# Hand-over between the second routing half and the expert phase: normalisation and transpose copy-out shared with the Vector engine, weight splits started earlier, filler matmuls on the Tensor engine

A Trainium2 kernel in raw Bass, reviewed for correctness before it was run.

## The reference

~~~python
import numpy as np
import jax
import jax.numpy as jnp
def _softmax(x, axis=-1):
    return jax.nn.softmax(x, axis=axis)
def _gelu(x):
    return jax.nn.gelu(x, approximate=True)
def _silu(x):
    return jax.nn.silu(x)
def _sigmoid(x):
    return jax.nn.sigmoid(x)
def _layernorm(x, axis=-1, eps=1e-05):
    m = jnp.mean(x, axis=axis, keepdims=True)
    v = jnp.var(x, axis=axis, keepdims=True)
    return (x - m) / jnp.sqrt(v + eps)
def _scatter_add(tgt, idx, src, axis=0):
    return tgt.at[idx].add(src)
def _segment_sum(src, seg, n):
    return jax.ops.segment_sum(src, seg, n)
kernel_name = 'mk_flamingo_gated_d1_seqx_r8_a998d9'
def setup_inputs(seed: int=0):
    np.random.seed(seed)
    _w = jnp.asarray
    def _rec_inputs():
        import jax
        import jax.numpy as jnp
        _rk = jax.random.key(seed)
        x = 4.136e-05 + 0.9999 * jax.random.normal(jax.random.fold_in(_rk, 1), (4, 256, 256), jnp.float32)
        _lenS = 256 - jax.random.randint(jax.random.fold_in(_rk, 7), (4,), 0, max(1, 256 // 4) + 1, jnp.int32)
        _lenS2 = 256 - jax.random.randint(jax.random.fold_in(_rk, 8), (4,), 0, max(1, 256 // 4) + 1, jnp.int32)
        _ctx_1024P = jax.random.normal(jax.random.fold_in(_rk, 11), (4, 16, 128), jnp.float32)
        _ctx_1024c = jax.random.dirichlet(jax.random.fold_in(_rk, 511), 0.3 * jnp.ones((16,), jnp.float32), (4, 256))
        _ctx_1024t = jnp.einsum('bsk,bkd->bsd', _ctx_1024c, _ctx_1024P)
        _ctx_1024t = _ctx_1024t * jax.lax.rsqrt(jnp.mean(jnp.square(_ctx_1024t)) + 1e-12) * 0.953939
        ctx_1024 = -0.000292821 + 1.00034 * (_ctx_1024t + 0.3 * jax.random.normal(jax.random.fold_in(_rk, 611), (4, 256, 128), jnp.float32))
        _g = jax.random.normal(jax.random.fold_in(_rk, 9001), (2, 1), jnp.float32)
        _g = jnp.sign(_g) * jnp.maximum(jnp.abs(_g), 1.0) + (_g == 0) * 1.0
        g_xattn = _g[0]
        g_ffn = _g[1]
        return (x, ctx_1024, g_xattn, g_ffn)
    x, ctx_1024, g_xattn, g_ffn = _rec_inputs()
    def _L0_xattn_setup():
        import jax, jax.numpy as jnp
        import numpy as np
        import math
        B, L, DM = (2, 256, 128)
        DS, DC, EXP = (16, 4, 2)
        DI = EXP * DM
        DR = math.ceil(DM / 16)
        DT_MIN, DT_MAX, DT_FLOOR = (0.001, 0.1, 0.0001)
        def _ssm_forward(hidden_states, z, in_proj_w, conv_w, conv_b, x_proj_w, dt_proj_w, dt_proj_b, A_log, D):
            b = hidden_states.shape[0]
            x = jnp.einsum('ed,bld->bel', in_proj_w, hidden_states)
            xp = jnp.pad(x, ((0, 0), (0, 0), (DC - 1, 0)))
            xc = jax.lax.conv_general_dilated(xp, conv_w[:, None, :], window_strides=(1,), padding='VALID', dimension_numbers=('NCH', 'OIH', 'NCH'), feature_group_count=DI)
            u = jax.nn.silu(xc + conv_b[None, :, None])
            x_dbl = jnp.einsum('ke,bel->bkl', x_proj_w, u)
            dt_lo = x_dbl[:, :DR]
            Bm = x_dbl[:, DR:DR + DS]
            Cm = x_dbl[:, DR + DS:]
            delta = jax.nn.softplus(jnp.einsum('er,brl->bel', dt_proj_w, dt_lo) + dt_proj_b[None, :, None])
            A = -jnp.exp(A_log)
            def step(state, xs):
                d_t, B_t, C_t, u_t = xs
                dA = jnp.exp(d_t[..., None] * A)
                state = state * dA + (d_t * u_t)[..., None] * B_t[:, None, :]
                y_t = jnp.einsum('ben,bn->be', state, C_t)
                return (state, y_t)
            xs = (jnp.moveaxis(delta, -1, 0), jnp.moveaxis(Bm, -1, 0), jnp.moveaxis(Cm, -1, 0), jnp.moveaxis(u, -1, 0))
            state0 = jnp.zeros((b, DI, DS), delta.dtype)
            _, ys = jax.lax.scan(step, state0, xs)
            y = jnp.moveaxis(ys, 0, -1)
            y = y + D[None, :, None] * u
            y = y * jax.nn.silu(z)
            return jnp.swapaxes(y, 1, 2)
        key = jax.random.key(seed)
        ks = jax.random.split(key, 8)
        hidden_states = jax.random.normal(ks[0], (B, L, DM), jnp.float32)
        z = jax.random.normal(ks[1], (B, DI, L), jnp.float32)
        in_proj_w = jax.random.normal(ks[2], (DI, DM), jnp.float32) * DM ** (-0.5)
        conv_w = jax.random.normal(ks[3], (DI, DC), jnp.float32) * DC ** (-0.5)
        conv_b = jnp.zeros((DI,), jnp.float32)
        x_proj_w = jax.random.normal(ks[4], (DR + 2 * DS, DI), jnp.float32) * DI ** (-0.5)
        dt_std = DR ** (-0.5)
        dt_proj_w = jax.random.uniform(ks[5], (DI, DR), jnp.float32, -dt_std, dt_std)
        dt = jnp.exp(jax.random.uniform(ks[6], (DI,), jnp.float32) * (math.log(DT_MAX) - math.log(DT_MIN)) + math.log(DT_MIN))
        dt = jnp.clip(dt, DT_FLOOR)
        dt_proj_b = dt + jnp.log(-jnp.expm1(-dt))
        A_log = jnp.log(jnp.broadcast_to(jnp.arange(1, DS + 1, dtype=jnp.float32), (DI, DS)))
        D = jnp.ones((DI,), jnp.float32)
        return dict(hidden_states=hidden_states, z=z, in_proj_w=in_proj_w, conv_w=conv_w, conv_b=conv_b, x_proj_w=x_proj_w, dt_proj_w=dt_proj_w, dt_proj_b=dt_proj_b, A_log=A_log, D=D)
    _L0_xattn_all = _L0_xattn_setup()
    _L0_xattn_in = {k: v for k, v in _L0_xattn_all.items() if k in ('in_proj_w', 'conv_w', 'conv_b', 'x_proj_w', 'dt_proj_w', 'dt_proj_b', 'A_log', 'D')}
    del _L0_xattn_all
    def _L0_ffn_setup():
        import jax, jax.numpy as jnp
        import numpy as np
        B, S, D, M, E, K = (4, 256, 256, 512, 8, 2)
        def _routed_moe(x, gate_w, w0, w1, wo):
            T = x.shape[0]
            logits = jnp.einsum('td,de->te', x, gate_w)
            top_logits, top_idx = jax.lax.top_k(logits, K)
            top_w = jax.nn.softmax(top_logits, axis=-1)
            cw = jnp.zeros((T, E), dtype=x.dtype).at[jnp.arange(T)[:, None], top_idx].add(top_w)
            out = jnp.zeros_like(x)
            for e in range(E):
                h = jax.nn.silu(x @ w0[e]) * (x @ w1[e])
                out = out + cw[:, e:e + 1] * (h @ wo[e])
            return out
        key = jax.random.key(seed)
        ks = jax.random.split(key, 5)
        inputs = jax.random.normal(ks[0], (B, S, D), dtype=jnp.float32)
        gate_w = jax.random.normal(ks[1], (D, E), dtype=jnp.float32) * D ** (-0.5)
        w0 = jax.random.normal(ks[2], (E, D, M), dtype=jnp.float32) * D ** (-0.5)
        w1 = jax.random.normal(ks[3], (E, D, M), dtype=jnp.float32) * D ** (-0.5)
        wo = jax.random.normal(ks[4], (E, M, D), dtype=jnp.float32) * M ** (-0.5)
        decoder_segment_ids = jax.random.randint(jax.random.fold_in(key, 1), (B, S), 0, 2).astype(jnp.int32)
        decoder_positions = jnp.tile(jnp.arange(S, dtype=jnp.int32)[None, :], (B, 1))
        return {'inputs': inputs, 'gate_w': gate_w, 'w0': w0, 'w1': w1, 'wo': wo, 'decoder_segment_ids': decoder_segment_ids, 'decoder_positions': decoder_positions}
    _L0_ffn_all = _L0_ffn_setup()
    _L0_ffn_in = {k: v for k, v in _L0_ffn_all.items() if k in ('gate_w', 'w0', 'w1', 'wo', 'decoder_segment_ids', 'decoder_positions')}
    del _L0_ffn_all
    return {'x': x, 'ctx_1024': ctx_1024, 'g_xattn': g_xattn, 'g_ffn': g_ffn, 'L0_xattn_in_proj_w': _L0_xattn_in['in_proj_w'], 'L0_xattn_conv_w': _L0_xattn_in['conv_w'], 'L0_xattn_conv_b': _L0_xattn_in['conv_b'], 'L0_xattn_x_proj_w': _L0_xattn_in['x_proj_w'], 'L0_xattn_dt_proj_w': _L0_xattn_in['dt_proj_w'], 'L0_xattn_dt_proj_b': _L0_xattn_in['dt_proj_b'], 'L0_xattn_A_log': _L0_xattn_in['A_log'], 'L0_xattn_D': _L0_xattn_in['D'], 'L0_ffn_gate_w': _L0_ffn_in['gate_w'], 'L0_ffn_w0': _L0_ffn_in['w0'], 'L0_ffn_w1': _L0_ffn_in['w1'], 'L0_ffn_wo': _L0_ffn_in['wo'], 'L0_ffn_decoder_segment_ids': _L0_ffn_in['decoder_segment_ids'], 'L0_ffn_decoder_positions': _L0_ffn_in['decoder_positions']}
def reference(x, ctx_1024, g_xattn, g_ffn, L0_xattn_in_proj_w, L0_xattn_conv_w, L0_xattn_conv_b, L0_xattn_x_proj_w, L0_xattn_dt_proj_w, L0_xattn_dt_proj_b, L0_xattn_A_log, L0_xattn_D, L0_ffn_gate_w, L0_ffn_w0, L0_ffn_w1, L0_ffn_wo, L0_ffn_decoder_segment_ids, L0_ffn_decoder_positions):
    import jax
    import jax.numpy as jnp
    def _L0_xattn_ref(hidden_states, z, in_proj_w, conv_w, conv_b, x_proj_w, dt_proj_w, dt_proj_b, A_log, D):
        import jax, jax.numpy as jnp
        import numpy as np
        import math
        B, L, DM = (2, 256, 128)
        DS, DC, EXP = (16, 4, 2)
        DI = EXP * DM
        DR = math.ceil(DM / 16)
        DT_MIN, DT_MAX, DT_FLOOR = (0.001, 0.1, 0.0001)
        def _ssm_forward(hidden_states, z, in_proj_w, conv_w, conv_b, x_proj_w, dt_proj_w, dt_proj_b, A_log, D):
            b = hidden_states.shape[0]
            x = jnp.einsum('ed,bld->bel', in_proj_w, hidden_states)
            xp = jnp.pad(x, ((0, 0), (0, 0), (DC - 1, 0)))
            xc = jax.lax.conv_general_dilated(xp, conv_w[:, None, :], window_strides=(1,), padding='VALID', dimension_numbers=('NCH', 'OIH', 'NCH'), feature_group_count=DI)
            u = jax.nn.silu(xc + conv_b[None, :, None])
            x_dbl = jnp.einsum('ke,bel->bkl', x_proj_w, u)
            dt_lo = x_dbl[:, :DR]
            Bm = x_dbl[:, DR:DR + DS]
            Cm = x_dbl[:, DR + DS:]
            delta = jax.nn.softplus(jnp.einsum('er,brl->bel', dt_proj_w, dt_lo) + dt_proj_b[None, :, None])
            A = -jnp.exp(A_log)
            def step(state, xs):
                d_t, B_t, C_t, u_t = xs
                dA = jnp.exp(d_t[..., None] * A)
                state = state * dA + (d_t * u_t)[..., None] * B_t[:, None, :]
                y_t = jnp.einsum('ben,bn->be', state, C_t)
                return (state, y_t)
            xs = (jnp.moveaxis(delta, -1, 0), jnp.moveaxis(Bm, -1, 0), jnp.moveaxis(Cm, -1, 0), jnp.moveaxis(u, -1, 0))
            state0 = jnp.zeros((b, DI, DS), delta.dtype)
            _, ys = jax.lax.scan(step, state0, xs)
            y = jnp.moveaxis(ys, 0, -1)
            y = y + D[None, :, None] * u
            y = y * jax.nn.silu(z)
            return jnp.swapaxes(y, 1, 2)
        return _ssm_forward(hidden_states, z, in_proj_w, conv_w, conv_b, x_proj_w, dt_proj_w, dt_proj_b, A_log, D)
    def _L0_ffn_ref(inputs, gate_w, w0, w1, wo, decoder_segment_ids, decoder_positions):
        import jax, jax.numpy as jnp
        import numpy as np
        B, S, D, M, E, K = (4, 256, 256, 512, 8, 2)
        def _routed_moe(x, gate_w, w0, w1, wo):
            T = x.shape[0]
            logits = jnp.einsum('td,de->te', x, gate_w)
            top_logits, top_idx = jax.lax.top_k(logits, K)
            top_w = jax.nn.softmax(top_logits, axis=-1)
            cw = jnp.zeros((T, E), dtype=x.dtype).at[jnp.arange(T)[:, None], top_idx].add(top_w)
            out = jnp.zeros_like(x)
            for e in range(E):
                h = jax.nn.silu(x @ w0[e]) * (x @ w1[e])
                out = out + cw[:, e:e + 1] * (h @ wo[e])
            return out
        b, s, d = inputs.shape
        x = inputs.reshape(b * s, d)
        out = _routed_moe(x, gate_w, w0, w1, wo)
        return out.reshape(b, s, d)
    x = x + jnp.tanh(g_xattn[0]) * _L0_xattn_ref(ctx_1024, _layernorm(x, axis=-1), L0_xattn_in_proj_w, L0_xattn_conv_w, L0_xattn_conv_b, L0_xattn_x_proj_w, L0_xattn_dt_proj_w, L0_xattn_dt_proj_b, L0_xattn_A_log, L0_xattn_D)
    x = x + jnp.tanh(g_ffn[0]) * _L0_ffn_ref(_layernorm(x, axis=-1), L0_ffn_gate_w, L0_ffn_w0, L0_ffn_w1, L0_ffn_wo, L0_ffn_decoder_segment_ids, L0_ffn_decoder_positions)
    return x
_drawn_inputs = setup_inputs
def setup_inputs(seed=0):
    import zlib
    import numpy as np
    out = dict(_drawn_inputs(seed))
    spreads = {'L0_xattn_conv_b': (0.0, 0.1), 'L0_xattn_D': (1.0, 0.2)}
    factors = {}
    for name, (base, spread) in spreads.items():
        noise = np.random.default_rng([zlib.crc32(name.encode()), seed]).standard_normal(out[name].shape)
        drawn = base * np.exp(spread * noise) if base else spread * noise
        out[name] = jnp.asarray(drawn.astype(out[name].dtype))
    for name, factor in factors.items():
        out[name] = (out[name] * factor).astype(out[name].dtype)
    return out
~~~

## The kernel before

This version passed the check below.

Parts that the change does not touch are left out, as marked.

~~~python
from contextlib import ExitStack
import numpy as np
import concourse.bass as bass
from concourse import mybir
F32 = mybir.dt.float32
F32R = mybir.dt.float32r
I32 = mybir.dt.int32
U32 = mybir.dt.uint32
ALU = mybir.AluOpType
ACT = mybir.ActivationFunctionType
AX_X = mybir.AxisListType.X
P = 128
B, L, DX = 4, 256, 256
DM, DI, DS, DC, DR = 128, 256, 16, 4, 8
E, MH, TOPK = 8, 512, 2
TOK = B * L
NBLK = TOK // P
NQ = 2
QB = B // NQ
QT = QB * L
QBLK = QT // P
CH = P // DS
GRP = 64
NG = DI // GRP
TPG = GRP // CH
TPH = 2 * TPG
SLOTS = (TOK * TOPK - E) // P + E
EPS = 1e-5
PE_POST = (34, 43, 47, 51)
GATE_AT = (20, 36, 52)
RESIDUAL_AT, RSTD_AT, BEST_AT, PLACE_AT = 39, 43, 53, 57
ROOT_AT, NORM_AT, XNT_AT = 42, 44, 48
LEAD = 4
ACT_UPPER = [(2, 1, 0), (2, 1, 1), (4, 1, 2), (4, 1, 3)] + [(4 * c + 4 + m // 2 * 2, c, m) for c in (2, 3) for m in range(4)]
POOL_LOWER = [(4, (1, 0)), (8, (1, 1)), (12, (2, 0)), (16, (2, 1)), (20, (3, 0)), (24, (3, 1))]
DVE_SPLIT = [(3, 1, 2), (6, 1, 3), (9, 2, None), (13, 3, None), (18, 2, 2), (20, 2, 3), (23, 3, 2), (25, 3, 3)]
UNROLL = 6
POOL_EARLY = 3
ROW = DX + 1
AHEAD = 2
RING = 4
def build(nc, x, ctx_1024, g_xattn, g_ffn, in_proj_w, conv_w, conv_b, x_proj_w, dt_proj_w, dt_proj_b,
          A_log, D, gate_w, w0, w1, wo, out):
    stack = ExitStack()
    with stack:
        def sb(name, shape, dt=F32):
            return stack.enter_context(nc.sbuf_tensor(name, shape, dt))
        def sem(name):
            return stack.enter_context(nc.semaphore(name))
        at_W = -(-nc.sbuf_base // 32) * 32
        W0 = sb("W0", [P, E, 2, MH])
        W1 = sb("W1", [P, E, 2, MH])
        WO = sb("WO", [P, E, 4, DX])
# ... lines 54 to 167 left out
        PD = [stack.enter_context(nc.psum_tensor(f"PD{i}", [P, 512], F32)) for i in range(2)]
        PU = [stack.enter_context(nc.psum_tensor(f"PU{i}", [P, 512], F32)) for i in range(2)]
        PY = stack.enter_context(nc.psum_tensor("PY", [P, 2, QT], F32))
        PZ = [stack.enter_context(nc.psum_tensor(f"PZ{i}", [P, 512], F32)) for i in range(2)]
# ... lines 172 to 177 left out
        CONV = [bank[i] for i in (0, 1)]
        XI = [bank[i] for i in (2, 4)]
        DT = [bank[i][0:DR, :] for i in (5, 1)]
        BC = [[bank[6], bank[0]], [bank[5], bank[6]]]
        DRAW = [bank[i] for i in (3, 7, 2, 4)]
        x_slots = nc.dram_tensor("x_slots", [E * TOK, ROW], F32, kind="Internal").ap()
        y_rows = nc.dram_tensor("y_rows", [TOPK * TOK + P, DX], F32, kind="Internal").ap()
# ... lines 185 to 195 left out
        delta_ok, du_ok, hi_ok, dve_lo = ([sem(f"{n}{c}") for c in range(2 * NQ)] for n in ("delta_ok", "du_ok", "hi_ok", "dve_lo"))
        pool_lo = sem("pool_lo")
        skip_ok, gz_ok, turned_ps = sem("skip_ok"), sem("gz_ok"), sem("turned_ps")
        d_spread, du_spread, exp_done, dbu_done, scan_done, hc_done, y_done = map(
            sem, ("d_spread", "du_spread", "exp_done", "dbu_done", "scan_done", "hc_done", "y_done"))
        empty_ok, emptied = sem("empty_ok"), sem("emptied")
        dest0_ok, dest1_ok, dest_ok = sem("dest0_ok"), sem("dest1_ok"), sem("dest_ok")
        first_out = [sem(f"first_out{r}") for r in range(QBLK)]
        x2_ok, stats2_ok, std2_ok, rstd2_ok, xn_ok, xnT_ps, xnT_ok, logit_ps, logit_ok = map(
            sem, ("x2_ok", "stats2_ok", "std2_ok", "rstd2_ok", "xn_ok", "xnT_ps", "xnT_ok", "logit_ps", "logit_ok"))
        route, mask_ok, rank_ps, rank_out, egap_ok, slots_ok, pos_ok, scattered = map(
            sem, ("route", "mask_ok", "rank_ps", "rank_out", "egap_ok", "slots_ok", "pos_ok", "scattered"))
        table_ok = sem("table_ok")
        W0_hi_ok, W1_hi_ok, W0_split, W1_split, xT_split = map(sem, ("W0_hi_ok", "W1_hi_ok", "W0_split", "W1_split", "xT_split"))
        gap_ok, cols_ok = sem("gap_ok"), sem("cols_ok")
        x_in = [sem("x_in0"), sem("x_in1")]
        xT_ps, xT_ok, g_ps, u_ps, silu_ok, hid_ok, hidT_ps, hidT_ok, y_ps, y_sb = map(
            sem, ("xT_ps", "xT_ok", "g_ps", "u_ps", "silu_ok", "hid_ok", "hidT_ps", "hidT_ok", "y_ps", "y_sb"))
        y_out = [sem("y_out0"), sem("y_out1")]
        fetched = [sem(f"fetched{j}") for j in range(NBLK // 2)]
        comb = [sem("comb0"), sem("comb1")]
        stored = sem("stored")
        block = stack.enter_context(nc.Block())
        def part_of(c, m):
            k = m % 2
            return (d_parts, du_parts)[m // 2][:, 2 * c + k, :], (delta, du)[m // 2][c], k
        def upper(eng, copy, c, m):
# ... lines 223 to 225 left out
            copy(parts[rows, :], src[rows, :]).then_inc(hi_ok[c], 1)
        def lower(eng, c, m, done):
            parts, src, k = part_of(c, m)
            rows, other = slice(GRP * k, GRP * (k + 1)), slice(GRP * (1 - k), GRP * (2 - k))
            eng.wait_ge(hi_ok[c], m + 1)
            eng.tensor_tensor(parts[other, :], src[rows, :], parts[rows, :], ALU.subtract).then_inc(done, 1)
        def delta_and_du(eng, c):
            eng.wait_ge(sp_ln_ok, c + 1)
            eng.wait_ge(base_ok, c + 1)
            eng.tensor_tensor(delta[c], sp_ln[c], sp_rest[c], ALU.add).then_inc(delta_ok[c], 1)
            eng.wait_ge(delta_ok[c], 1)
            eng.tensor_tensor(du[c], delta[c], u[:, c // 2, c % 2, :], ALU.mult).then_inc(du_ok[c], 1)
        @block.sync
        def _(sp):
            sp.dma_start(ctx_sb, ctx_1024.rearrange("b (r p) d -> p (b r) d", p=P)).then_inc(ld["ctx"], 16)
            sp.dma_start(inw, in_proj_w.rearrange("(h p) d -> p h d", p=P)).then_inc(ld["inw"], 16)
            sp.dma_start(convw[:, :, :], conv_w.rearrange("(h p) k -> p h k", p=P)).then_inc(ld["convw"], 16)
            sp.dma_start(xs[:, :, :], x.rearrange("b (r p) d -> p (b r) d", p=P)).then_inc(ld["x"], 16)
            sp.wait_ge(ld["small"], 16 * 7)
            sp.wait_ge(ld["x"], 16)
            for e in range(E):
                sp.dma_start(W0[:, e, :, :], w0[e].rearrange("(k p) m -> p k m", p=P)).then_inc(ld["w"], 16)
                sp.dma_start(W1[:, e, :, :], w1[e].rearrange("(k p) m -> p k m", p=P)).then_inc(ld["w"], 16)
            sp.wait_ge(empty_ok, 2)
            for e in range(E):
# ... lines 251 to 255 left out
            for e in range(E):
                sp.dma_start(WO[:, e, :, :], wo[e].rearrange("(k p) n -> p k n", p=P)).then_inc(ld["w"], 16)
            sp.wait_ge(scattered, 16 * NBLK)
            def slot_in(s, i):
                tile = sp.value_load(slot_tab[0:1, 1, bass.ds(s, 1)], min_val=0, max_val=E * NBLK - 1)
# ... lines 261 to 283 left out
        def _(pool):
# ... lines 285 to 299 left out
            pool.affine_select(out=sum16[:, :, :], in_=sum16[:, :, :], compare_op=ALU.is_ge, fill=0.0, base=0,
                               pattern=[[DS * CH, TPH], [-DS, P]], channel_multiplier=1).then_inc(consts, 1)
            pool.affine_select(out=before[:, :], in_=before[:, :], compare_op=ALU.is_gt, fill=0.0, base=0,
                               pattern=[[1, P]], channel_multiplier=-1).then_inc(consts, 1)
            pool.memset(carry[:, :, 0:1], 0.0).then_inc(consts, 1)
            for tab, pattern in ((iota_e, [[0, QBLK], [1, E]]), (region, [[0, QBLK], [TOK, E]]), (iota_k, [[0, E], [P, NBLK]]),
                                 (iota_s, [[1, SLOTS], [0, E]])):
                pool.iota(tab[:, :, :], pattern=pattern, base=0, channel_multiplier=0,
                          allow_small_or_imprecise_dtypes=True).then_inc(consts, 1)
            pool.iota(iota_8e[:, :], pattern=[[NBLK, E]], base=0, channel_multiplier=0,
                      allow_small_or_imprecise_dtypes=True).then_inc(consts, 1)
            pool.wait_ge(consts, 17)
            pool.affine_select(out=sum16[:, :, :], in_=sum16[:, :, :], compare_op=ALU.is_ge, fill=0.0, base=DS - 1,
                               pattern=[[-DS * CH, TPH], [DS, P]], channel_multiplier=-1).then_inc(consts, 1)
            pool.iota(dest_of[:, :, :], pattern=[[TOK, TOPK], [P, NBLK]], base=0, channel_multiplier=1).then_inc(consts, 1)
            pool.wait_ge(smallT_ps, 1)
# ... lines 316 to 318 left out
            for c in range(2 * NQ):
                pool.wait_ge(relu_ok, c + 1)
                pool.wait_ge(rest_ok, c + 1)
                pool.tensor_tensor(sp_rest[c], sp_relu[c], sp_rest[c], ALU.subtract).then_inc(base_ok, 1)
            pool.wait_ge(base_ok, 2 * NQ)
            for m in range(2):
                lower(pool, 0, m, pool_lo)
                pool.wait_ge(pool_lo, m + 1)
            def times_C(q, at, end):
                pool.wait_ge(bc_ok[q], 2)
                with pool.Fori(0, (end - at) // RING) as t:
                    for i in range(RING):
                        n = RING * t + (at + i)
                        pool.wait_ge(scan_done, n + 1 + AHEAD)
                        pool.wait_ge(y_done, n + 1)
                        pool.tensor_tensor(hC[:, i % 2, :], states[:, i, :], C_rep[:, q, :],
                                           ALU.mult).then_inc(hc_done, 1)
            at = 0
            for k, (after, (c, m)) in enumerate(POOL_LOWER):
# ... lines 338 to 342 left out
            times_C(0, at, 2 * TPH)
            times_C(1, 2 * TPH, 4 * TPH)
            def split_W1(experts):
                for e in experts:
                    pool.wait_ge(W1_hi_ok, e + 1)
                    pool.tensor_tensor(W1_lo[:, e, :, :].rearrange("p k m -> p (k m)"), W1[:, e, :, :].rearrange("p k m -> p (k m)"),
                                       W1_hi[:, e, :, :].rearrange("p k m -> p (k m)"), ALU.subtract).then_inc(W1_split, 1)
            pool.wait_ge(emptied, 16 * E)
            pool.wait_ge(consts, 19)
            for q in range(NQ):
                if q:
                    split_W1(range(POOL_EARLY))
                pool.wait_ge(xn_ok, (q + 1) * QBLK)
                cut = slice(q * QBLK, (q + 1) * QBLK)
                pool.tensor_copy(row_dest[:, cut, 0], dest_of[:, 0, cut]).then_inc(dest0_ok, 1)
                pool.wait_ge(dest0_ok, q + 1)
                pool.wait_ge(pos_ok, q + 1)
                for k in range(TOPK):
                    for r in range(QBLK):
                        i = q * QBLK + r
                        if k:
                            pool.wait_ge(first_out[r], 16 * (q + 1))
                            pool.tensor_copy(row_dest[:, i, :], dest_of[:, 1, i:i + 1]).then_inc(dest1_ok, 1)
                            pool.wait_ge(dest1_ok, i + 1)
                        pool.indirect_dma_start(out=x_slots, out_offset=bass.IndirectOffsetOnAxis(ap=pos[:, q, k, r:r + 1], axis=0),
                                                in_=rows[:, i, :], in_offset=None).then_inc(scattered if k else first_out[r], 16)
            split_W1(range(POOL_EARLY, E))
            def keep_dest(s):
# ... lines 371 to 385 left out
        def _(act):
            for v, vec in enumerate((conv_b, dt_proj_b, D)):
                act.dma_start(vec_rows[2 * v:2 * v + 2, :], vec.rearrange("(h p) -> h p", p=P)).then_inc(ld["small"], 16)
            act.dma_start(xproj_sb[:, :], x_proj_w).then_inc(ld["small"], 16)
            act.dma_start(dtw_sb[:, :, :], dt_proj_w.rearrange("(h p) r -> p h r", p=P)).then_inc(ld["small"], 16)
            act.dma_start(Alog_sb[:, :], A_log.rearrange("(j c) n -> j (c n)", c=CH)).then_inc(ld["small"], 16)
            act.dma_start(gate_sb[:, :, :], gate_w.rearrange("(k p) e -> p k e", p=P)).then_inc(ld["small"], 16)
            for i, gv in enumerate((g_xattn, g_ffn)):
                act.dma_start(gates[:, i:i + 1], gv.rearrange("(a n) -> a n", a=1).to_broadcast((P, 1))).then_inc(ld["gates"], 16)
            act.wait_ge(inwT_ps_ok, 1)
            act.activation(inwT, inwT_ps, ACT.Copy).then_inc(inwT_ok, 1)
            for h in range(2):
                act.wait_ge(tapT_ps, h + 1)
                act.activation(tapwT[:, h, :, :].rearrange("p k e -> p (k e)"), bank[6 + h], ACT.Copy).then_inc(tapT_ok, 1)
            act.wait_ge(ld["gates"], 32)
            act.activation(tg[:, :], gates[:, :], ACT.Tanh).then_inc(tanh_ok, 1)
            act.wait_ge(stats_ok, NBLK * 2 + 1)
            act.activation(std[:, 0, :], vare[:, 0, :], ACT.Sqrt).then_inc(std_ok, 1)
            act.wait_ge(cols_ok, 1)
            def exp_table():
                act.activation(scratch[:, :], tg[0:1, 0:1], ACT.Exp).then_inc(table_ok, 1)
            def normed(q):
                act.wait_ge(rstd2_ok, 2 * q + 2)
                for i in range(q * QBLK, (q + 1) * QBLK):
                    act.activation(xn[:, i, :], xs[:, i, :], ACT.Identity, bias=nmr[:, i:i + 1],
                                   scale=rstd[:, 1, i:i + 1]).then_inc(xn_ok, 1)
            def xnT_out(q):
                for k in range(2):
                    act.wait_ge(xnT_ps, 2 * q + k + 1)
                    act.activation(xnT[:, k, :], PZ[k][:, :], ACT.Copy).then_inc(xnT_ok, 1)
            def silu_u(c):
                q, h = divmod(c, 2)
                if q:
                    act.wait_ge(taps_ok[h], DC)
                else:
                    act.wait_ge(conv_ps, c + 1)
                act.activation(u[:, q, h, :], u[:, q, h, :] if q else CONV[c], ACT.Silu, bias=cols[:, 0, h:h + 1]).then_inc(u_ok, 1)
            def silu_z(i):
                act.activation(zs[:, i, :], xs[:, i, :], ACT.Silu, bias=nmr[:, i:i + 1],
                               scale=rstd[:, 0, i:i + 1]).then_inc(zs_ok, 1)
            act.wait_ge(rstd_ok, 2)
            for i in range(2):
                silu_z(i)
# ... lines 429 to 453 left out
            def decay(at, end):
                with act.Fori(at // 2, end // 2) as t:
                    for i in range(2):
# ... lines 457 to 459 left out
                        act.activation(dA[:, i, :].rearrange("p (b l) -> p b l", b=QB)[:, :, 1:L],
                                       PD[i][:, :].rearrange("p (b l) -> p b l", b=QB)[:, :, 1:L],
                                       ACT.Exp, scale=Aneg[:, bass.ds(n, 1)]).then_inc(exp_done, 1)
            def root(q):
                act.wait_ge(stats2_ok, (q + 1) * (2 * QBLK + 1))
# ... lines 465 to 468 left out
                    decay(at, after)
                    at = after
                upper(act, act_copy, c, m)
            decay(at, ROOT_AT)
            root(0)
            act.wait_ge(table_ok, 1)
            exp_table()
            decay(ROOT_AT, NORM_AT)
            normed(0)
            decay(NORM_AT, XNT_AT)
            xnT_out(0)
            decay(XNT_AT, NQ * 2 * TPH)
            root(1)
            normed(1)
            xnT_out(1)
            act.wait_ge(ld["w"], 16 * 3 * E)
            act.wait_ge(turned_ps, NQ * QB)
            for e in range(E):
                if e == E - 1:
                    act.wait_ge(logit_ps, NQ)
                for W, hi, done in ((W1, W1_hi, W1_hi_ok), (W0, W0_hi, W0_hi_ok)):
                    act.activation(hi[:, e, :, :].rearrange("p k m -> p (k m)"), W[:, e, :, :].rearrange("p k m -> p (k m)"),
                                   ACT.Copy).then_inc(done, 1)
            act.wait_ge(gap_ok, 1)
            act.activation(egap[:, :], gap[:, :], ACT.Exp).then_inc(egap_ok, 1)
            act.wait_ge(scattered, 16 * NBLK)
            def xT_out(s, i):
                act.wait_ge(xT_ps, s + 1)
                if not (isinstance(s, int) and s < 2):
                    act.wait_ge(u_ps, s - 1)
                act.activation(xT_hi[i].rearrange("p k t -> p (k t)"), bank[6][:, i * DX:(i + 1) * DX], ACT.Copy).then_inc(xT_ok, 1)
            def silu(s, i):
                act.wait_ge(g_ps, s + 1)
                if not (isinstance(s, int) and s < 2):
                    act.wait_ge(hidT_ps, s - 1)
                act.activation(hid[:, i, :], bank[i][:, :], ACT.Silu).then_inc(silu_ok, 1)
            def y_store(s, i, reused):
                act.wait_ge(y_ps, s + 1)
                if reused is not None:
                    act.wait_ge(y_out[i], reused)
                act.activation(y_tile[i], bank[7][:, i * DX:(i + 1) * DX], ACT.Copy).then_inc(y_sb, 1)
            xT_out(0, 0)
            xT_out(1, 1)
# ... lines 512 to 528 left out
        def _(pe):
            pe.wait_ge(consts, 3)
            pe.wait_ge(ld["ctx"], 16)
            for t in range(NBLK):
                pe.transpose(bank[4 + t // 4][:, (t % 4) * P:(t % 4 + 1) * P], ctx_sb[:, t, :], ident[:, :]).then_inc(ctxT_ps, 1)
            pe.wait_ge(ld["inw"], 16)
            for h in range(2):
                mm = pe.transpose(inwT_ps[:, h * P:(h + 1) * P], inw[:, h, :], ident[:, :])
# ... lines 537 to 559 left out
            def of_u(w, dest, q, done):
                for h in range(2):
                    mm = pe.matmul(dest, w[h], u[:, q, h, :], start=(h == 0), stop=(h == 1))
                mm.then_inc(done, 1)
            w_dt = [xprojT_dt[:, h, :] for h in range(2)]
            w_B, w_C = ([w[:, h, :, :].rearrange("p c n -> p (c n)") for h in range(2)] for w in (xprojT_B, xprojT_C))
            def delta_raw(q):
                pe.wait_ge(dt_ok, q + 1)
                for h in range(2):
                    pe.matmul(DRAW[2 * q + h], dtwT[:, h, :], dt_lo[:, q, :], start=True, stop=True).then_inc(draw_ps, 1)
            pe.wait_ge(small_ok, 5)
            pe.wait_ge(u_ok, 2)
# ... lines 572 to 582 left out
            def spread_tile(g, j, n):
                pe.wait_ge(exp_done, n + 1)
                pe.matmul(PD[j % 2][:, :], spread[:, j, :], d_parts[:, bass.ds(g, 1), :].rearrange("p o t -> p (o t)"),
                          start=True, stop=True).then_inc(d_spread, 1)
                pe.wait_ge(dbu_done, n + 1)
                pe.matmul(PU[j % 2][:, :], spread[:, j, :], du_parts[:, bass.ds(g, 1), :].rearrange("p o t -> p (o t)"),
                          start=True, stop=True).then_inc(du_spread, 1)
            def sum_states(h, j, n):
                pe.wait_ge(hc_done, n + 1 + RING)
                pe.matmul(PY[:, bass.ds(h, 1), :].rearrange("p o t -> p (o t)"), sum16[:, j, :], hC[:, j % 2, :],
                          start=(j == 0), stop=(j == TPH - 1)).then_inc(y_done, 1)
            def half(q, it, last=False, hooks={}):
                if q:
# ... lines 596 to 602 left out
                        hooks[j]()
            def turn_gz(q):
                pe.wait_ge(gz_ok, 2 * q + 2)
                if q:
                    pe.wait_ge(rank_out, 1)
                for r in range(QB):
                    for l in range(2):
                        for h in range(2):
                            mm = pe.transpose(PZ[r][:, l * DX + h * P:l * DX + (h + 1) * P],
                                              zs[:, q * QBLK + 2 * r + h, l * P:(l + 1) * P], ident[:, :])
                    mm.then_inc(turned_ps, 1)
            def turn_xn(q):
                pe.wait_ge(xn_ok, (q + 1) * QBLK)
                for k in range(2):
                    for r in range(QBLK):
                        mm = pe.transpose(PZ[k][:, r * P:(r + 1) * P], xn[:, q * QBLK + r, k * P:(k + 1) * P], ident[:, :])
                    mm.then_inc(xnT_ps, 1)
            def router(q):
                pe.wait_ge(xnT_ok, 2 * q + 2)
                for r in range(QBLK):
                    for k in range(2):
                        mm = pe.matmul(PZ[1][:, r * E:(r + 1) * E], xnT[:, k, r * P:(r + 1) * P], gate_sb[:, k, :],
                                       start=(k == 0), stop=(k == 1))
                mm.then_inc(logit_ps, 1)
            def ranks(q):
                pe.wait_ge(mask_ok, q + 1)
                m = mask[:, q, :, :].rearrange("p t e -> p (t e)")
                pe.matmul(PZ[0][:, 0:QBLK * E], before[:, :], m, start=True, stop=True)
                pe.matmul(PZ[0][:, 64:64 + QBLK * E], ones[:, :], m, start=True, stop=True).then_inc(rank_ps, 1)
            pe.wait_ge(spread_ok, 1)
            pe.wait_ge(abs_ok, 4)
# ... lines 634 to 638 left out
                pe.wait_ge(hi_ok[c], 4)
                pe.wait_ge(pool_lo, 2 * (c + 1))
                pe.wait_ge(dve_lo[c], 2)
            parts_of(0)
            for j in range(LEAD):
                spread_tile(0, j, j)
            due = TPH - LEAD - 1
            half(0, 0, hooks={due: lambda: parts_of(1)})
            half(0, 1, hooks={due: lambda: (parts_of(2), parts_of(3))})
            post = {n: (lambda work=work: work(0)) for n, work in zip(PE_POST, (turn_gz, turn_xn, router, ranks))}
            half(1, 2, hooks={n - 2 * TPH: work for n, work in post.items()})
            half(1, 3, last=True, hooks={n - 3 * TPH: work for n, work in post.items()})
            turn_gz(1)
            turn_xn(1)
            router(1)
            ranks(1)
            pe.wait_ge(slots_ok, 1)
            pe.wait_ge(ld["w"], 16 * 3 * E)
            def x_turn(s, i, loaded):
                pe.wait_ge(x_in[i], loaded)
                if not (isinstance(s, int) and s < 1):
                    pe.wait_ge(xT_split, s)
                for k in range(2):
                    mm = pe.transpose(bank[6][:, i * DX + k * P:i * DX + (k + 1) * P], x_tile[i][:, k * P:(k + 1) * P], ident[:, :])
                mm.then_inc(xT_ps, 1)
            def product(hi, lo, dest, i, expert, done):
                terms = [(x, w, k) for x, w in ((xT_hi, hi), (xT_hi, lo), (xT_lo, hi)) for k in range(2)]
                for n, (x, w, k) in enumerate(terms):
                    mm = pe.matmul(dest[i][:, :], x[i][:, k, :], w[:, bass.ds(expert, 1), k, :].rearrange("p o m -> p (o m)"),
                                   start=(n == 0), stop=(n == len(terms) - 1))
                mm.then_inc(done, 1)
            def gate(s, i, expert):
                pe.wait_ge(xT_split, s + 1)
# ... lines 672 to 693 left out
            def expert_of(s):
                return pe.value_load(slot_tab[0:1, 0, bass.ds(s, 1)], min_val=0, max_val=E - 1)
            def step(s, i, loaded, turn=True, nxt=True):
                now = expert_of(s)
                if nxt:
# ... lines 699 to 723 left out
        def _(dve):
# ... lines 725 to 810 left out
            dve.wait_ge(rest_ok, 4)
            dve.memset(dA[:, :, :].rearrange("p i (b l) -> p (i b) l", b=QB)[:, :, 0:1], 0.0).then_inc(scan_done, AHEAD)
            def drive(q, j, n):
                dve.wait_ge(du_spread, n + 1)
                dve.wait_ge(hc_done, n + 1)
                dve.tensor_tensor(states[:, j, :], PU[j % 2][:, :], B_rep[:, q, :], ALU.mult).then_inc(dbu_done, 1)
            def scan(j, n):
                dve.wait_ge(exp_done, n + 1 + AHEAD)
                dve.wait_ge(dbu_done, n + 1 + AHEAD)
                dve.tensor_tensor_scan(states[:, j, :], dA[:, j % 2, :], states[:, j, :], 0.0,
                                       ALU.mult, ALU.add).then_inc(scan_done, 1)
            def drive_and_scan(q, j, n):
                if q < NQ:
# ... lines 824 to 839 left out
                tiles_to(q, at, (q + 1) * 2 * TPH)
            def gated(q, h, it):
                dve.wait_ge(y_done, AHEAD + (it + 1) * TPH)
                if it:
                    dve.wait_ge(gz_ok, it)
                yb = PY[:, bass.ds(h, 1), :].rearrange("p o t -> p (o t)")
                uh = u[:, q, bass.ds(h, 1), :].rearrange("p o t -> p (o t)")
                dve.scalar_tensor_tensor(out=skip[:, :], in0=uh, scalar=cols[:, 2, bass.ds(h, 1)], in1=yb,
                                         op0=ALU.mult, op1=ALU.add).then_inc(skip_ok, 1)
                dve.wait_ge(skip_ok, it + 1)
                zh = zs[:, :, :].rearrange("p (r h) l -> p h r l", h=2)[:, bass.ds(h, 1), 2 * q:2 * q + 2, :].rearrange("p o r l -> p (o r) l")
                dve.tensor_tensor(zh, skip[:, :].rearrange("p (r l) -> p r l", r=QB), zh, ALU.mult).then_inc(gz_ok, 1)
            def residual(q):
                for r in range(QB):
                    b = q * QB + r
                    dve.wait_ge(turned_ps, b + 1)
                    xb = xs[:, 2 * b:2 * b + 2, :].rearrange("p t d -> p (t d)")
                    dve.scalar_tensor_tensor(out=xb, in0=PZ[r][:, :], scalar=tg[:, 0:1], in1=xb,
                                             op0=ALU.mult, op1=ALU.add).then_inc(x2_ok, 1)
                base = q * (2 * QBLK + 1)
                for r in range(QBLK):
                    dve.wait_ge(x2_ok, q * QB + r // 2 + 1)
                    dve.bn_stats(stats[:, 1, q * QBLK + r, :], xs[:, q * QBLK + r, :]).then_inc(stats2_ok, 1)
                for r in range(QBLK):
                    dve.wait_ge(stats2_ok, base + QBLK + r)
                    dve.bn_aggr(mv[:, 1, q * QBLK + r, :], stats[:, 1, q * QBLK + r, :]).then_inc(stats2_ok, 1)
                dve.wait_ge(stats2_ok, base + 2 * QBLK)
                cut = slice(q * QBLK, (q + 1) * QBLK)
                dve.tensor_scalar(vare[:, 1, cut], mv[:, 1, cut, 1], EPS, None, ALU.add).then_inc(stats2_ok, 1)
            def normed(q):
                cut = slice(q * QBLK, (q + 1) * QBLK)
                dve.wait_ge(std2_ok, q + 1)
                dve.reciprocal(rstd[:, 1, cut], std[:, 1, cut]).then_inc(rstd2_ok, 1)
                dve.wait_ge(rstd2_ok, 2 * q + 1)
                dve.scalar_tensor_tensor(out=nmr[:, cut], in0=mv[:, 1, cut, 0], scalar=-1.0, in1=rstd[:, 1, cut],
                                         op0=ALU.mult, op1=ALU.mult).then_inc(rstd2_ok, 1)
            steps = [0]
            def link(ins):
# ... lines 878 to 880 left out
            def best_two(q):
# ... lines 882 to 903 left out
                dve.tensor_tensor(mask[:, q, :, :], hot[:, q, 0, :, :], hot[:, q, 1, :, :], ALU.add).then_inc(mask_ok, 1)
            def rows_of(q, start, dest, done):
                pv = place[:, q, :, :]
                link(dve.tensor_tensor(pv, rank[:, q, :, :], start, ALU.add))
# ... lines 908 to 913 left out
                link(dve.tensor_reduce(pos_f[:, q, :, :].rearrange("p k t -> p (k t)"),
                                       place_hot[:, q, :, :, :].rearrange("p k t e -> p (k t) e"), AX_X, ALU.add))
                dve.tensor_copy(dest[:, q, :, :], pos_f[:, q, :, :]).then_inc(done, 1)
            def places(q):
                dve.wait_ge(rank_ps, q + 1)
                dve.wait_ge(consts, 18)
                sums = blocksum[:, q, :, :]
                dve.tensor_copy(rank[:, q, :, :].rearrange("p t e -> p (t e)"), PZ[0][:, 0:QBLK * E]).then_inc(rank_out, 1)
                dve.wait_ge(rank_out, 2 * q + 1)
                dve.tensor_copy(sums, PZ[0][:, 64:64 + QBLK * E].rearrange("p (t e) -> p e t", e=E)).then_inc(rank_out, 1)
                dve.wait_ge(rank_out, 2 * q + 2)
                link(dve.tensor_tensor_scan(upto[:, q, :, :].rearrange("p e t -> p (e t)"), carry[:, :, :].rearrange("p e t -> p (e t)"),
# ... lines 926 to 935 left out
                rows_of(q, region[:, :, :], pos, pos_ok)
            dve.sem_inc(dbu_done, AHEAD)
            drive(0, 0, 0)
            split_c = [(after, lambda c=c, m=m: delta_and_du(dve, c) if m is None else lower(dve, c, m, dve_lo[c]))
                       for after, c, m in DVE_SPLIT]
            run(0, 0, *sorted([*split_c, (GATE_AT[0], lambda: gated(0, 0, 0))], key=lambda w: w[0]))
            run(1, 2 * TPH, (GATE_AT[1], lambda: gated(0, 1, 1)), (RESIDUAL_AT, lambda: residual(0)), (RSTD_AT, lambda: normed(0)),
                (GATE_AT[2], lambda: gated(1, 0, 2)),
                (BEST_AT, lambda: best_two(0)), (PLACE_AT, lambda: places(0)))
            gated(1, 1, 3)
            residual(1)
            normed(1)
            best_two(1)
            places(1)
            dve.tensor_tensor(gap[:, :], top[:, :, 1], top[:, :, 0], ALU.subtract).then_inc(gap_ok, 1)
            cnt = count[:, 1, :].rearrange("p (e o) -> p e o", o=1).to_broadcast((P, E, NBLK))
            link(dve.tensor_tensor(over[:, :, :], cnt, iota_k[:, :, :], ALU.is_gt))
            link(dve.tensor_reduce(tiles[:, :], over[:, :, :], AX_X, ALU.add))
            link(dve.tensor_tensor_scan(tile_end[:, :], ones[:, 0:E], tiles[:, :], 0.0, ALU.mult, ALU.add))
            link(dve.tensor_tensor(first_slot[:, :], tile_end[:, :], tiles[:, :], ALU.subtract))
            per_slot = lambda v: v[:, :].rearrange("p (o e) -> p o e", o=1).to_broadcast((P, SLOTS, E))
            link(dve.tensor_tensor(ended[:, :, :], iota_s[:, :, :], per_slot(tile_end), ALU.is_ge))
            link(dve.tensor_tensor(begun[:, :, :], iota_s[:, :, :], per_slot(first_slot), ALU.is_ge))
            link(dve.tensor_reduce(slot_f[:, 0, :], ended[:, :, :], AX_X, ALU.add))
            link(dve.tensor_tensor(row_shift[:, :], iota_8e[:, :], first_slot[:, :], ALU.subtract))
            link(dve.tensor_tensor(begun[:, :, :], begun[:, :, :], ended[:, :, :], ALU.subtract))
            link(dve.tensor_tensor(begun[:, :, :], begun[:, :, :], per_slot(row_shift), ALU.mult))
            link(dve.tensor_reduce(slot_f[:, 1, :], begun[:, :, :], AX_X, ALU.add))
            link(dve.tensor_tensor(slot_f[:, 1, :], slot_f[:, 1, :], iota_s[:, :, 0], ALU.add))
            link(dve.tensor_scalar(slot_f[:, 0, :], slot_f[:, 0, :], float(E - 1), None, ALU.min))
            dve.tensor_copy(slot_tab[:, :, :], slot_f[:, :, :]).then_inc(slots_ok, 1)
            dve.wait_ge(egap_ok, 1)
            link(dve.tensor_scalar(eden[:, :], egap[:, :], 1.0, None, ALU.add))
            link(dve.reciprocal(eden[:, :], eden[:, :]))
            link(dve.tensor_scalar(wts[:, 0, :], eden[:, :], tg[:, 1:2], None, ALU.mult))
            link(dve.tensor_tensor(wts[:, 1, :], wts[:, 0, :], egap[:, :], ALU.mult))
            for e in range(E):
                dve.wait_ge(W0_hi_ok, e + 1)
                dve.tensor_tensor(W0_lo[:, e, :, :].rearrange("p k m -> p (k m)"), W0[:, e, :, :].rearrange("p k m -> p (k m)"),
                                  W0_hi[:, e, :, :].rearrange("p k m -> p (k m)"), ALU.subtract).then_inc(W0_split, 1)
            def split_x(s, i):
                dve.wait_ge(xT_ok, s + 1)
                dve.tensor_tensor(xT_lo[i].rearrange("p k t -> p (k t)"), bank[6][:, i * DX:(i + 1) * DX],
                                  xT_hi[i].rearrange("p k t -> p (k t)"), ALU.subtract).then_inc(xT_split, 1)
            def hidden(s, i):
                dve.wait_ge(silu_ok, s + 1)
                dve.wait_ge(u_ps, s + 1)
                dve.tensor_tensor(hid[:, i, :], bank[2 + i][:, :], hid[:, i, :], ALU.mult).then_inc(hid_ok, 1)
            def turned(s, i, used):
                dve.wait_ge(hidT_ps, s + 1)
                if used is not None:
                    dve.wait_ge(y_ps, used)
# ... lines 988 to 1004 left out
            for i in range(NBLK):
                dve.wait_ge(fetched[i // 2], 16 * TOPK)
                for k in range(TOPK):
                    dve.scalar_tensor_tensor(out=xs[:, i, :], in0=got[k][:, i, :], scalar=wts[:, k, i:i + 1],
                                             in1=xs[:, i, :], op0=ALU.mult, op1=ALU.add).then_inc(comb[k], 1)
                    if k == 0:
                        dve.wait_ge(comb[0], i + 1)
INPUTS = ("x", "ctx_1024", "g_xattn", "g_ffn", "L0_xattn_in_proj_w", "L0_xattn_conv_w", "L0_xattn_conv_b",
          "L0_xattn_x_proj_w", "L0_xattn_dt_proj_w", "L0_xattn_dt_proj_b", "L0_xattn_A_log", "L0_xattn_D",
          "L0_ffn_gate_w", "L0_ffn_w0", "L0_ffn_w1", "L0_ffn_wo")
def kernel(**inputs):
# ... lines 1016 to 1019 left out
    for name in INPUTS:
        a = np.ascontiguousarray(inputs[name])
        arrays["in_" + name] = a
        args.append(nc.dram_tensor("in_" + name, a.shape, mybir.dt.from_np(a.dtype), kind="ExternalInput").ap())
    out = nc.dram_tensor("out", (B, L, DX), F32, kind="ExternalOutput").ap()
# ... lines 1025 to 1028 left out
~~~

## The change

The change shortens the stretch between the end of the state-space scan and the first expert tile. The Scalar engine starts rounding W0 as soon as the last spread matmul has finished. The Vector engine takes over normalising the second half, copies one half of its transpose out of PSUM, and splits two experts of W0 early. Filler matmuls into a free PSUM bank keep the Tensor engine's clock up while routing and scattering run.

~~~diff
--- before.py
+++ after.py
@@ -34,8 +34,10 @@
 ACT_UPPER = [(2, 1, 0), (2, 1, 1), (4, 1, 2), (4, 1, 3)] + [(4 * c + 4 + m // 2 * 2, c, m) for c in (2, 3) for m in range(4)]
 POOL_LOWER = [(4, (1, 0)), (8, (1, 1)), (12, (2, 0)), (16, (2, 1)), (20, (3, 0)), (24, (3, 1))]
 DVE_SPLIT = [(3, 1, 2), (6, 1, 3), (9, 2, None), (13, 3, None), (18, 2, 2), (20, 2, 3), (23, 3, 2), (25, 3, 3)]
 UNROLL = 6
+DVE_EARLY = 2
+WARM = (5, 1, 3)
 POOL_EARLY = 3
 ROW = DX + 1
 AHEAD = 2
 RING = 4
@@ -204,9 +206,9 @@
         x2_ok, stats2_ok, std2_ok, rstd2_ok, xn_ok, xnT_ps, xnT_ok, logit_ps, logit_ok = map(
             sem, ("x2_ok", "stats2_ok", "std2_ok", "rstd2_ok", "xn_ok", "xnT_ps", "xnT_ok", "logit_ps", "logit_ok"))
         route, mask_ok, rank_ps, rank_out, egap_ok, slots_ok, pos_ok, scattered = map(
             sem, ("route", "mask_ok", "rank_ps", "rank_out", "egap_ok", "slots_ok", "pos_ok", "scattered"))
-        table_ok = sem("table_ok")
+        table_ok, xn1_ok, xnT1_ok = sem("table_ok"), sem("xn1_ok"), sem("xnT1_ok")
         W0_hi_ok, W1_hi_ok, W0_split, W1_split, xT_split = map(sem, ("W0_hi_ok", "W1_hi_ok", "W0_split", "W1_split", "xT_split"))
         gap_ok, cols_ok = sem("gap_ok"), sem("cols_ok")
         x_in = [sem("x_in0"), sem("x_in1")]
         xT_ps, xT_ok, g_ps, u_ps, silu_ok, hid_ok, hidT_ps, hidT_ok, y_ps, y_sb = map(
@@ -351,9 +353,9 @@
             pool.wait_ge(consts, 19)
             for q in range(NQ):
                 if q:
                     split_W1(range(POOL_EARLY))
-                pool.wait_ge(xn_ok, (q + 1) * QBLK)
+                pool.wait_ge(xn1_ok if q else xn_ok, QBLK)
                 cut = slice(q * QBLK, (q + 1) * QBLK)
                 pool.tensor_copy(row_dest[:, cut, 0], dest_of[:, 0, cut]).then_inc(dest0_ok, 1)
                 pool.wait_ge(dest0_ok, q + 1)
                 pool.wait_ge(pos_ok, q + 1)
@@ -412,8 +414,11 @@
             def xnT_out(q):
                 for k in range(2):
                     act.wait_ge(xnT_ps, 2 * q + k + 1)
                     act.activation(xnT[:, k, :], PZ[k][:, :], ACT.Copy).then_inc(xnT_ok, 1)
+            def upper_W(W, hi, e, done):
+                act.activation(hi[:, e, :, :].rearrange("p k m -> p (k m)"), W[:, e, :, :].rearrange("p k m -> p (k m)"),
+                               ACT.Copy).then_inc(done, 1)
             def silu_u(c):
                 q, h = divmod(c, 2)
                 if q:
                     act.wait_ge(taps_ok[h], DC)
@@ -477,19 +482,24 @@
             normed(0)
             decay(NORM_AT, XNT_AT)
             xnT_out(0)
             decay(XNT_AT, NQ * 2 * TPH)
+            act.wait_ge(ld["w"], 16 * 3 * E)
+            act.wait_ge(du_spread, NQ * 2 * TPH)
+            for e in range(6):
+                upper_W(W0, W0_hi, e, W0_hi_ok)
+            act.wait_ge(turned_ps, NQ * QB)
+            for e in range(3):
+                upper_W(W1, W1_hi, e, W1_hi_ok)
             root(1)
-            normed(1)
-            xnT_out(1)
-            act.wait_ge(ld["w"], 16 * 3 * E)
-            act.wait_ge(turned_ps, NQ * QB)
-            for e in range(E):
+            act.wait_ge(xnT_ps, 2 * NQ)
+            act.activation(xnT[:, 1, :], PZ[1][:, :], ACT.Copy).then_inc(xnT1_ok, 1)
+            for e in range(6, E):
+                upper_W(W0, W0_hi, e, W0_hi_ok)
+            for e in range(3, E):
                 if e == E - 1:
                     act.wait_ge(logit_ps, NQ)
-                for W, hi, done in ((W1, W1_hi, W1_hi_ok), (W0, W0_hi, W0_hi_ok)):
-                    act.activation(hi[:, e, :, :].rearrange("p k m -> p (k m)"), W[:, e, :, :].rearrange("p k m -> p (k m)"),
-                                   ACT.Copy).then_inc(done, 1)
+                upper_W(W1, W1_hi, e, W1_hi_ok)
             act.wait_ge(gap_ok, 1)
             act.activation(egap[:, :], gap[:, :], ACT.Exp).then_inc(egap_ok, 1)
             act.wait_ge(scattered, 16 * NBLK)
             def xT_out(s, i):
@@ -611,15 +621,15 @@
                             mm = pe.transpose(PZ[r][:, l * DX + h * P:l * DX + (h + 1) * P],
                                               zs[:, q * QBLK + 2 * r + h, l * P:(l + 1) * P], ident[:, :])
                     mm.then_inc(turned_ps, 1)
             def turn_xn(q):
-                pe.wait_ge(xn_ok, (q + 1) * QBLK)
+                pe.wait_ge(xn1_ok if q else xn_ok, QBLK)
                 for k in range(2):
                     for r in range(QBLK):
                         mm = pe.transpose(PZ[k][:, r * P:(r + 1) * P], xn[:, q * QBLK + r, k * P:(k + 1) * P], ident[:, :])
                     mm.then_inc(xnT_ps, 1)
             def router(q):
-                pe.wait_ge(xnT_ok, 2 * q + 2)
+                pe.wait_ge(xnT1_ok if q else xnT_ok, 2)
                 for r in range(QBLK):
                     for k in range(2):
                         mm = pe.matmul(PZ[1][:, r * E:(r + 1) * E], xnT[:, k, r * P:(r + 1) * P], gate_sb[:, k, :],
                                        start=(k == 0), stop=(k == 1))
@@ -647,12 +657,21 @@
             half(0, 1, hooks={due: lambda: (parts_of(2), parts_of(3))})
             post = {n: (lambda work=work: work(0)) for n, work in zip(PE_POST, (turn_gz, turn_xn, router, ranks))}
             half(1, 2, hooks={n - 2 * TPH: work for n, work in post.items()})
             half(1, 3, last=True, hooks={n - 3 * TPH: work for n, work in post.items()})
+            def keep_warm(n):
+                for _ in range(n):
+                    pe.matmul(PD[0][:, :], ident[:, :], WO[:, 0, 0:2, :].rearrange("p k n -> p (k n)"), start=True, stop=True)
+            pe.wait_ge(ld["w"], 16 * 3 * E)
+            pe.wait_ge(exp_done, NQ * 2 * TPH + AHEAD)
             turn_gz(1)
+            keep_warm(WARM[0])
             turn_xn(1)
             router(1)
+            keep_warm(WARM[1])
             ranks(1)
+            pe.wait_ge(scattered, 16 * (NBLK - 2))
+            keep_warm(WARM[2])
             pe.wait_ge(slots_ok, 1)
             pe.wait_ge(ld["w"], 16 * 3 * E)
             def x_turn(s, i, loaded):
                 pe.wait_ge(x_in[i], loaded)
@@ -848,8 +867,13 @@
                                          op0=ALU.mult, op1=ALU.add).then_inc(skip_ok, 1)
                 dve.wait_ge(skip_ok, it + 1)
                 zh = zs[:, :, :].rearrange("p (r h) l -> p h r l", h=2)[:, bass.ds(h, 1), 2 * q:2 * q + 2, :].rearrange("p o r l -> p (o r) l")
                 dve.tensor_tensor(zh, skip[:, :].rearrange("p (r l) -> p r l", r=QB), zh, ALU.mult).then_inc(gz_ok, 1)
+            def split_W0(experts):
+                for e in experts:
+                    dve.wait_ge(W0_hi_ok, e + 1)
+                    dve.tensor_tensor(W0_lo[:, e, :, :].rearrange("p k m -> p (k m)"), W0[:, e, :, :].rearrange("p k m -> p (k m)"),
+                                      W0_hi[:, e, :, :].rearrange("p k m -> p (k m)"), ALU.subtract).then_inc(W0_split, 1)
             def residual(q):
                 for r in range(QB):
                     b = q * QB + r
                     dve.wait_ge(turned_ps, b + 1)
@@ -944,8 +968,14 @@
                 (BEST_AT, lambda: best_two(0)), (PLACE_AT, lambda: places(0)))
             gated(1, 1, 3)
             residual(1)
             normed(1)
+            for i in range(QBLK, NBLK):
+                dve.tensor_scalar(xn[:, i, :], xs[:, i, :], mv[:, 1, i, 0:1], rstd[:, 1, i:i + 1],
+                                  ALU.subtract, ALU.mult).then_inc(xn1_ok, 1)
+            dve.wait_ge(xnT_ps, 2 * NQ - 1)
+            dve.tensor_copy(xnT[:, 0, :], PZ[0][:, :]).then_inc(xnT1_ok, 1)
+            split_W0(range(DVE_EARLY))
             best_two(1)
             places(1)
             dve.tensor_tensor(gap[:, :], top[:, :, 1], top[:, :, 0], ALU.subtract).then_inc(gap_ok, 1)
             cnt = count[:, 1, :].rearrange("p (e o) -> p e o", o=1).to_broadcast((P, E, NBLK))
@@ -968,12 +998,9 @@
             link(dve.tensor_scalar(eden[:, :], egap[:, :], 1.0, None, ALU.add))
             link(dve.reciprocal(eden[:, :], eden[:, :]))
             link(dve.tensor_scalar(wts[:, 0, :], eden[:, :], tg[:, 1:2], None, ALU.mult))
             link(dve.tensor_tensor(wts[:, 1, :], wts[:, 0, :], egap[:, :], ALU.mult))
-            for e in range(E):
-                dve.wait_ge(W0_hi_ok, e + 1)
-                dve.tensor_tensor(W0_lo[:, e, :, :].rearrange("p k m -> p (k m)"), W0[:, e, :, :].rearrange("p k m -> p (k m)"),
-                                  W0_hi[:, e, :, :].rearrange("p k m -> p (k m)"), ALU.subtract).then_inc(W0_split, 1)
+            split_W0(range(DVE_EARLY, E))
             def split_x(s, i):
                 dve.wait_ge(xT_ok, s + 1)
                 dve.tensor_tensor(xT_lo[i].rearrange("p k t -> p (k t)"), bank[6][:, i * DX:(i + 1) * DX],
                                   xT_hi[i].rearrange("p k t -> p (k t)"), ALU.subtract).then_inc(xT_split, 1)
~~~

## The check

The check is the build for the chip, then a run in the instruction-level simulator with its race detector on. The run must end, and the outputs must be finite and agree with the reference within bounds. The ways it can end:

A. it passes
B. a data race: two accesses to the same memory (SBUF, PSUM or DRAM) that nothing orders, a PSUM bank conflict among them
C. a semaphore race: a wait that different increments can meet, or an increment or clear that is not ordered with a wait and can change what the wait sees
D. deadlock or hang: instructions wait on each other for ever, whether the build finds the cycle, the simulator stops, or the run times out
E. NaN or inf turns up in an output or on the way
F. wrong values: finite, but they differ from the reference by more than the check allows
G. a read of memory that was never written or still holds another tile's data, or an access out of bounds
H. the build refuses the kernel: no space, an operand or instruction that the hardware rules do not allow, or a check of the builder such as low-precision accumulation
I. the chip stops the program with an error

## The review, before the run

**Semaphore counts**

TPH is 16, so there are `NQ * 2 * TPH` = 64 tiles.
- `du_spread` ends at 64. `exp_done` ends at 64 + AHEAD = 66, since `scan` already waits for `n + 1 + AHEAD`. Both new waits ask for exactly these totals.
- `turned_ps` ends at 4 and the Scalar engine waits for 4.
- `xn_ok` now ends at 4. `xn1_ok` gets 4 from the Vector engine. Both Pool and PE wait for QBLK = 4 on the right one.
- `xnT1_ok` gets one increment from Vector and one from Scalar. The only wait is for 2, the full sum, so arrival order does not matter.
- `W0_hi_ok` and `W1_hi_ok` still rise in expert order (0–5 then 6–7; 0–2 then 3–7). The `e + 1` waits in `split_W0` and `split_W1` still name the right expert.

**Deadlock**

- Scalar needs `turned_ps` 4, which PE gives after `gz_ok` 4 and the weight loads.
- `root(1)` needs the statistics, which need only `turned_ps`.
- Vector's `xn1_ok` feeds `turn_xn(1)`, whose `xnT_ps` feeds both copies, then router, mask, ranks, `pos_ok` and Pool's scatters.
- PE's wait on `scattered` comes after `ranks(1)`, and Pool needs nothing later from PE. No cycle is visible.

**PSUM**

- `keep_warm` writes `PD[0]`. Its last reader is `decay`, covered by `exp_done` 66. Later expert writes there come from PE too.
- Vector reads `PZ[0]` after `xnT_ps` 3, while PE writes `PZ[1]`. Scalar reads `PZ[1]` after 4. `router(1)` overwrites `PZ[1]` only after `xnT1_ok` 2.
- `ranks(1)` rewrites `PZ[0]` after `mask_ok` 2, which follows the Vector copy in program order.

**SBUF**

- `xn` for blocks 4–7 reads `xs`, `mv` and `rstd` after the `x2_ok`, `stats2_ok` and `rstd2_ok` waits.
- `xnT` is rewritten only after `xnT_ps` 3 or 4, behind `router(0)` on PE.
- `WO` is fully loaded (`ld["w"]` 384) before the fillers read it. `WO[:, 0, 0:2, :]` flattens to 512 columns, one bank.
- The hi buffers probably share space with scan-phase tensors in declarations not shown. `d_parts` plus `du_parts` is 32 KiB, the size of `W0_hi`, and `du_spread` 64 would free it. The old loop put both last-expert writes behind `logit_ps`; now only `W1_hi[7]` waits for it. This is a residual data-race risk.

**Numerics**

`(x - mean) * rstd` replaces `x * rstd + nmr`. It is at least as accurate, and both pointer scalars are read per partition as [P, 1].

**Least trusted place**

`pe.wait_ge(scattered, 16 * (NBLK - 2))` waits for 96 out of a total of 128. `scattered` is raised by 16 by each of eight indirect DMAs on Pool's queue. Pool never waits on `scattered` between them; it waits only on `first_out[r]`, which belongs to the other scatter.

So the four DMAs of the second half can be outstanding together. After the 64 of the first half, any two of their completions, or a mix of partial ones, can bring the count to 96. The Trainium skill's "DMA: Bandwidth & Descriptors" says completion is not FIFO and asks for one semaphore per in-flight transfer rather than one per stream.

Every other visible wait on a DMA semaphore either takes the full total (`ld["w"]` 384, `emptied` 16·E, `scattered` 16·NBLK) or uses separate semaphores (`first_out{r}`, `fetched{j}`, `x_in0/1`). This wait breaks that pattern.

No data depends on it: the fillers read only `ident` and `WO`, so results would stay right. A detector that checks semaphores themselves can still reject a threshold that different increments may meet. The remaining doubt is whether it counts DMAs of one queue as completing in order.

Chances: A 35%, B 9%, C 48%, D 3%, E 1%, F 1%, G 1%, H 1%, I 1%.

Forecast: C

## The result

The version failed with a semaphore race.

~~~text
SemaphoreRace: PE (I-1731) waits for semaphore $196 scattered >= 96, which can be met by Pool (I-532) (incremented it to 16), Pool (I-538) (incremented it to 32), Pool (I-544) (incremented it to 48), Pool (I-550) (incremented it to 64), Pool (I-578) (incremented it to 80), Pool (I-584) (incremented it to 96) and also by Pool (I-532) (incremented it to 16), Pool (I-538) (incremented it to 32), Pool (I-544) (incremented it to 48), Pool (I-550) (incremented it to 64), Pool (I-590) (incremented it to 112), Pool (I-596) (incremented it to 128): on hardware the wait may pass after either.
~~~

## The repair

A later version passed the same check. Against the failing version:

~~~diff
--- before.py
+++ after.py
@@ -663,19 +663,19 @@
                     pe.matmul(PD[0][:, :], ident[:, :], WO[:, 0, 0:2, :].rearrange("p k n -> p (k n)"), start=True, stop=True)
             pe.wait_ge(ld["w"], 16 * 3 * E)
             pe.wait_ge(exp_done, NQ * 2 * TPH + AHEAD)
             turn_gz(1)
             keep_warm(WARM[0])
             turn_xn(1)
             router(1)
             keep_warm(WARM[1])
             ranks(1)
-            pe.wait_ge(scattered, 16 * (NBLK - 2))
+            pe.wait_ge(dest1_ok, NBLK)
             keep_warm(WARM[2])
             pe.wait_ge(slots_ok, 1)
             pe.wait_ge(ld["w"], 16 * 3 * E)
             def x_turn(s, i, loaded):
                 pe.wait_ge(x_in[i], loaded)
                 if not (isinstance(s, int) and s < 1):
                     pe.wait_ge(xT_split, s)
                 for k in range(2):
                     mm = pe.transpose(bank[6][:, i * DX + k * P:i * DX + (k + 1) * P], x_tile[i][:, k * P:(k + 1) * P], ident[:, :])
~~~

## Why

The fault is the wait added to PE ahead of the last group of filler matmuls: `pe.wait_ge(scattered, 16 * (NBLK - 2))`. With `TOK` = 1024, `NBLK` is 8, so the threshold is 96 of a final total of 128.

`scattered` is raised in one place, the end of Pool's `pool.indirect_dma_start(...)`, by `.then_inc(scattered if k else first_out[r], 16)`. Only the `k` = 1 DMAs raise it. Each half `q` issues four of them, one for each `r`, so there are eight increments of 16. The message lists eight Pool instructions, with values 16 to 128. In program order the first four (I-532, I-538, I-544, I-550) belong to `q` = 0 and the last four (I-578, I-584, I-590, I-596) to `q` = 1.

Pool does not wait on `scattered` between these DMAs. Before each one it waits on `first_out[r]`, which counts the `k` = 0 scatter of the same `r`, and on `dest1_ok`, which counts its own `tensor_copy`. Neither says that an earlier `k` = 1 scatter of the same half has finished.

The last four can therefore be in flight together. Once the first four have given 64, two more completions reach 96, and nothing fixes which two. The tool's two sets say this: the first four plus I-578 and I-584, or the first four plus I-590 and I-596. Program order gives the value 112 to I-590 and 128 to I-596, but completion order need not follow it.

The repair replaces that one line by `pe.wait_ge(dest1_ok, NBLK)`. `dest1_ok` is raised by 1 in each of eight trips, by Pool's copy into `row_dest`. After each copy Pool executes `pool.wait_ge(dest1_ok, i + 1)`. Eight is the full total, so only one set of increments can meet the wait, and those increments come one after another. This is a cure: the ambiguous threshold is gone.

No needed order is lost. The fillers read `ident` and `WO` and write `PD[0]`, none of which the scatters touch. The Scalar and sync engines still wait for `scattered` at `16 * NBLK`, the full total. The new wait marks the moment just before Pool issues the last scatter.

The other parts of the change all stand unaltered in the version that passed: the earlier W0 rounding, `xn1_ok`, `xnT1_ok`, `split_W0` and the first two `keep_warm` calls. They have nothing to do with this failure.

The evidence does not settle whether the checker would also accept a set that lacks one of the first four, because both printed sets contain them. Nor does it show how the repair changes the kernel's time.

## On a chip

The ambiguity is real on a chip: the Trainium skill's "DMA: Bandwidth & Descriptors" says that nothing orders DMAs across the 16 engines and that two DMAs in flight on one semaphore can fill each other's count. In this kernel it should do no harm to values, since by the code the wait only times filler matmuls that read `ident` and `WO`; at worst the fillers start somewhat earlier or later. No run on a chip is shown.

## The review in hindsight

The review named the failing line and chose the right letter. The deciding step was to compare the threshold with the total ("waits for 96 out of a total of 128") and then to look for a wait between the increments: "Pool never waits on `scattered` between them; it waits only on `first_out[r]`, which belongs to the other scatter." The quoted "only" leaves out `dest1_ok`, on which Pool also waits, but that wait counts Pool's own copies and changes nothing. The review also kept apart two questions that are easy to merge: whether data depends on the wait, and whether the wait itself is well defined.

It still left 35% on a pass, because it was unsure whether the detector treats DMAs of one queue as completing in order. The message answers that for the last four scatters: it does not. The message shows only the second half's DMAs changing places.

## What to carry to other kernels

When a change adds a wait on a DMA semaphore, compare its threshold with the total raised over all trips. A threshold below the total is well defined only if the increments beyond it cannot be issued until those below it have completed, so look for a wait between them that shows this, by the issuing engine or by one that it waits for. This check judged a wait that only sets timing and guards no data in the same way. For a mere progress signal, a compute semaphore raised one step at a time and awaited at its full total, as in the repair, passed the check.
